# A change to a kernel

A Trainium2 kernel in raw Bass. Each change is traced through the code before it is run; then its result is given, and at the end why.

## The inputs

From the reference program:

~~~python
kernel_name = 'mk_flamingo_gated_d1_seqx_r4_1289a8'
~~~

The reference program's inputs, by name, type and shape:

~~~text
x: float32 [32, 128, 256]
ctx_1024: float32 [32, 128, 256]
g_xattn: float32 [1]
g_ffn: float32 [1]
L0_xattn_w: float32 [1, 1, 256]
L0_xattn_u: float32 [1, 1, 256]
L0_ffn_clip_x: float32 [1]
L0_ffn_clip_down: float32 [1]
L0_ffn_w_gate: float32 [704, 256]
L0_ffn_w_up: float32 [704, 256]
L0_ffn_w_down: float32 [256, 704]
~~~

## The kernel

This version passes the check below.

~~~python
from contextlib import ExitStack
import concourse.bass as bass
from concourse import mybir
ALU = mybir.AluOpType
ACT = mybir.ActivationFunctionType
AX = mybir.AxisListType
F32 = mybir.dt.float32
BF16 = mybir.dt.bfloat16
I8 = mybir.dt.int8
P = 128
QMAX = 127.0
EPS = 1e-5
def wait(engine, semaphore, value):
    if isinstance(value, int) and value <= 0:
        return
    engine.wait_ge(semaphore, value)
def gated_rwkv_ffn(nc, x, ctx_kv, g_xattn, g_ffn, w, u, clip_x, clip_down, w_gate, w_up, w_down, out):
    SEQS, T, C = x.shape
    I = w_gate.shape[0]
    CH = C // P
    GS = 4
    GROUPS = SEQS // GS
    UNIT = GS * T
    GC = GS * C
    TOK = SEQS * T
    KI = I // P
    IR = I - KI * P
    KA = KI + 1
    BT = 1024
    BLOCKS = TOK // BT
    HB = KI * BT + BT // 2
    CK = 8
    CHUNKS = C // CK
    PAIRS = CHUNKS // 2
    CG = C // P
    LAGS = 2 * T - 1
    SLOTS = 6
    BANKS = 6
    HALF = CK * SEQS
    assert T == P and IR == P // 2 and UNIT == 512 and CH == 2 and 2 * HALF == 512 and CG == 2
    with ExitStack() as stack:
        def sb(name, shape, dt=F32):
            return stack.enter_context(nc.sbuf_tensor(name, shape, dt))
        def sem(name):
            return stack.enter_context(nc.semaphore(name))
        x_all = sb("x_all", [P, SEQS * C])
        z_t = sb("z_t", [P, CH, TOK])
        xq = sb("xq", [P, 2, 2, CH, 512], BF16)
        wgT = sb("wgT", [P, CH, KA * P], BF16)
        wuT = sb("wuT", [P, CH, KA * P], BF16)
        wdT = sb("wdT", [P, KA, C], BF16)
        w_scale = sb("w_scale", [P, 2, KA])
        ident = sb("ident", [P, P])
        ident_b = sb("ident_b", [P, P], BF16)
        ones = sb("ones", [P, P])
        flip = sb("flip", [P, P])
        small = sb("small", [P, 64])
        peaks = sb("peaks", [P, GROUPS])
        h_peaks = sb("h_peaks", [P, BLOCKS * KA])
        down_row = sb("down_row", [P, 2, C])
        silu_out = sb("silu_out", [P, 2, BT])
        up_out = sb("up_out", [P, BT])
        hidden = sb("hidden", [P, BLOCKS * HB])
        x8 = sb("x8", [P, 2, CH, 512], I8)
        h8_space = sb("h8_space", [P, 2 * HB // 4])
        WC = KA * C
        w_int = sb("w_int", [P, WC], I8)
        w_intb = sb("w_intb", [P, WC], BF16)
        ekp = hidden[:, 0:2 * SEQS * C]
        ek, pk = [ekp.rearrange("p (c q b) -> p q c b", q=2, b=SEQS)[:, q, :, :] for q in range(2)]
        at = 2 * SEQS * C
        ring = [hidden[:, at + i * GC:at + (i + 1) * GC] for i in range(SLOTS)]
        assert at + SLOTS * GC <= BLOCKS * HB and CK * T == GC
        def lag_tile(j):
            return ring[(GROUPS + j) % SLOTS].rearrange("p (g t) -> p g t", t=T)
        z_all = hidden[:, 0:SEQS * C]
        z_flat = z_t[:, :, :].rearrange("p h n -> p (h n)")
        ez = z_flat.rearrange("p (c b) -> p c b", b=SEQS)
        late = silu_out[:, :, :].rearrange("p s n -> p (s n)")
        den = h8_space[:, WC:WC + 2 * 512].rearrange("p (s n) -> p s n", s=2)
        rden = late[:, 0:2 * 512].rearrange("p (s n) -> p s n", s=2)
        mixed = late[:, 2 * 512:4 * 512].rearrange("p (s c b) -> p s c b", s=2, b=SEQS)
        lnd = up_out[:, 0:512]
        lag_w = late[:, 0:CG * LAGS].rearrange("p (i j) -> p i j", i=CG)
        lag_row = down_row[:, :, :].rearrange("p j c -> p (j c)")[:, 0:LAGS]
        xq_flat = xq[:, :, :, :, :].rearrange("p a b c d -> p (a b c d)").bitcast(F32)
        w_nat = [xq_flat[:, 0:WC], h8_space[:, 0:WC], xq_flat[:, 0:WC]]
        hq = z_flat[:, 0:HB].bitcast(BF16).rearrange("p (s n) -> p s n", s=2)
        ffn = [tile.rearrange("p (s n) -> p s n", s=4) for tile in (z_flat[:, HB:HB + 4 * 512], late)]
        h8 = h8_space[:, :].bitcast(I8).rearrange("p (s n) -> p s n", s=2)
        silu_even = [silu_out[:, 0, :], h8_space[:, 0:BT]]
        up_even = [up_out[:, :], h8_space[:, BT:2 * BT]]
        lag_dram = nc.dram_tensor("lag_w", [P, CG * LAGS], F32, kind="Internal")
        ps = stack.enter_context(nc.psum_tensor("ps", [P, 8, 512], F32))
        TURN = 6
        def z_bank(g):
            return (2, 6, 0)[g % 3]
        def pieces(b):
            return [(k, k + 1) for k in range(KA)] if b == 0 else [(0, KA // 2), (KA // 2, KA)]
        def piece(b, k):
            before = 0 if b == 0 else KA + 2 * (b - 1)
            return before + (k + 1 if b == 0 else 1 + k // (KA // 2))
        EVEN = (KA + 1) // 2
        ODD = KA // 2
        SUMS = TOK // (2 * T)
        dve_sums = [n for n in range(SUMS) if n >= SUMS - 8 and n % 4 >= 2]
        pool_sums = [n for n in range(SUMS) if n not in dve_sums]
        def turned(g):
            return ps[:, 2 * (g % 3):2 * (g % 3) + 2, :].rearrange("p a n -> p (a n)")
        def group(tile, g):
            return tile[:, :, g * GS:(g + 1) * GS]
        names = ["g_x", "g_f", "clx", "cld", "tanh_x", "tanh_f", "sgx", "sgd", "s_x", "inv_x", "s_h", "inv_h",
                 "top", "out_scale"]
        S = {n: small[:, i:i + 1] for i, n in enumerate(names)}
        wu = small[:, 16:16 + 2 * CG]
        down_scale = small[:, 24:26]
        down_inv = small[:, 26:28]
        top_all = small[:, 28:29]
        w_inv = sb("w_inv", [P, 2, KA])
        down_diag = sb("down_diag", [P, CH, P])
        mix_scale = sb("mix_scale", [P, 2, KA])
        bn1 = sb("bn1", [P, GS, 6])
        mv1 = sb("mv1", [P, SEQS, 2])
        ve1 = sb("ve1", [P, GS])
        rs1 = sb("rs1", [P, GS])
        nr1 = sb("nr1", [P, SEQS])
        mr1 = sb("mr1", [P, SEQS])
        bn2 = sb("bn2", [P, SEQS, 2, 6])
        mv2 = sb("mv2", [P, SEQS, 2])
        ve2 = sb("ve2", [P, GS])
        rs2 = sb("rs2", [P, SEQS])
        nr2 = sb("nr2", [P, SEQS])
        mr2 = sb("mr2", [P, SEQS])
        consts = sb("consts", [P, 3, GS])
        s = {n: sem(n) for n in (
            "gate_in", "up_in", "down_in", "g_x_in", "g_f_in", "clx_in", "cld_in", "w_in", "u_in",
            "ones_set", "ident_set", "flip_set", "lags_set", "lag_done", "lag_stored",
            "tanh_done", "clips_done", "prep",
            "w_rec", "w_quant", "w_cast", "w_turned", "w_stored",
            "ctx_back", "ek_done", "pk_done", "ab_done", "den_done", "ln_done", "rden_done", "mix_done", "x1_done",
            "bn1_done", "mv1_done", "ve1_done", "rs1_done", "sc1_done", "ez_done",
            "bn2_done", "mv2_done", "ve2_done", "rs2_done", "sc2_done", "z_done", "zT", "z_kept", "peak_done",
            "top_done", "topT",
            "scale_x", "x8_done", "xq_done", "gate_done", "up_done", "silu_done", "up_kept", "h_even", "h_odd",
            "hpeak_done", "h_top_done", "h_topT", "row_ps",
            "h8_done", "hq_done", "down_done", "ffn_done", "sum_done", "dve_sum_done", "out_done")}
        x_in = [sem(f"x_in{g}") for g in range(GROUPS)]
        ring_in = [sem(f"ring_in{i}") for i in range(SLOTS)]
        weights_in = s["gate_in"], s["up_in"], s["down_in"]
        block = stack.enter_context(nc.Block())
        x_v = x.rearrange("b t c -> t b c")
        ctx_v = ctx_kv.rearrange("b t c -> t b c")
        out_v = out.rearrange("b t c -> t b c")
        def seqs(tile, first, n):
            return tile[:, first * C:(first + n) * C].rearrange("p (b c) -> p b c", c=C)
        def half_bank(j, q):
            return ps[:, j % BANKS, :].rearrange("p (c q b) -> p q c b", q=2, b=SEQS)[:, q, :, :]
        @block.sync
        def _(sp):
            def load_values(name, src):
                sp.dma_start(S[name], src.rearrange("(a b) -> a b", a=1).broadcast_to([P, 1])) \
                    .then_inc(s[name + "_in"], 16)
            def load_ctx(g):
                if g >= SLOTS:
                    sp.wait_ge(s["ctx_back"], g - SLOTS + 1)
                sp.dma_start(ring[g % SLOTS].rearrange("p (b c) -> p b c", c=C),
                             ctx_v[:, g * GS:(g + 1) * GS, :]).then_inc(ring_in[g % SLOTS], 16)
            def load_x(g):
                sp.dma_start(seqs(x_all, g * GS, GS), x_v[:, g * GS:(g + 1) * GS, :]).then_inc(x_in[g], 16)
            def load_lags(j):
                before = GROUPS + j - SLOTS
                if before < GROUPS:
                    sp.wait_ge(s["ctx_back"], before + 1)
                else:
                    sp.wait_ge(s["ab_done"], before - GROUPS + 1)
                src = bass.AP(lag_dram, j * CK * LAGS, [[1, P], [LAGS, CK], [1, T]])
                sp.dma_start(lag_tile(j), src).then_inc(ring_in[(GROUPS + j) % SLOTS], 16)
            def load_weights(m):
                if m < 2:
                    src = (w_gate, w_up)[m]
                    rows = w_nat[m].rearrange("p (k c) -> p k c", c=C)
                    sp.dma_start(rows[:, 0:KI, :],
                                 src[0:KI * P, :].rearrange("(k p) c -> p k c", p=P)).then_inc(weights_in[m], 16)
                    for half in range(2):
                        sp.dma_start(rows[half * IR:(half + 1) * IR, KI, :],
                                     src[KI * P:I, :]).then_inc(weights_in[m], 16)
                else:
                    down, src = w_nat[m].rearrange("p (h i) -> p h i", h=CH), w_down.rearrange("(h p) i -> p h i", p=P)
                    sp.wait_ge(s["w_quant"], 1)
                    sp.dma_start(down[:, :, 0:I], src).then_inc(weights_in[m], 16)
                    sp.dma_start(down[:, :, I:KA * P], src[:, :, KI * P:I]).then_inc(weights_in[m], 16)
            with nc.allow_non_contiguous_dma("256 values, once"):
                sp.dma_start(wu[:, 0:CG], w.rearrange("a b (p i) -> p (a b i)", i=CG)).then_inc(s["w_in"], 16)
                sp.dma_start(wu[:, CG:2 * CG], u.rearrange("a b (p i) -> p (a b i)", i=CG)).then_inc(s["u_in"], 16)
            load_values("g_x", g_xattn)
            for g in range(GROUPS):
                load_x(g)
            for g in range(GROUPS):
                load_ctx(g)
            sp.wait_ge(s["lag_stored"], 16)
            for j in range(CHUNKS):
                load_lags(j)
                if j == 5:
                    load_weights(0)
                if j == 9:
                    load_weights(1)
                if j == 14:
                    load_weights(2)
                if j == 20:
                    load_values("g_f", g_ffn)
                    load_values("clx", clip_x)
                    load_values("cld", clip_down)
            for n in range(SUMS):
                if n in dve_sums:
                    sp.wait_ge(s["dve_sum_done"], dve_sums.index(n) + 1)
                else:
                    sp.wait_ge(s["sum_done"], pool_sums.index(n) + 1)
                sp.dma_start(out_v[:, 2 * n:2 * n + 2, :], seqs(x_all, 2 * n, 2)).then_inc(s["out_done"], 16)
            sp.wait_ge(s["out_done"], 16 * SUMS)
        @block.gpsimd
        def _(pool):
            nc.gpsimd.iota(lag_row[:, 0:T], [[-1, T]], base=T - 2, channel_multiplier=0,
                           allow_small_or_imprecise_dtypes=True).then_inc(s["lags_set"], 1)
            nc.gpsimd.iota(lag_row[:, T:LAGS], [[1, T - 1]], base=0, channel_multiplier=0,
                           allow_small_or_imprecise_dtypes=True).then_inc(s["lags_set"], 1)
            nc.gpsimd.memset(ones[:, :], 1.0).then_inc(s["ones_set"], 1)
            for i, value in enumerate((-0.5, EPS, -1.0)):
                nc.gpsimd.memset(consts[:, i, :], value).then_inc(s["ones_set"], 1)
            pool.wait_ge(s["ones_set"], 4)
            nc.gpsimd.affine_select(out=ident[:, :], in_=ones[:, :], compare_op=ALU.is_equal, fill=0.0, base=0,
                                    pattern=[[-1, P]], channel_multiplier=1).then_inc(s["ident_set"], 1)
            pool.wait_ge(s["ident_set"], 1)
            nc.gpsimd.tensor_copy(ident_b[:, :], ident[:, :]).then_inc(s["ident_set"], 1)
            pool.wait_ge(s["ident_set"], 2)
            nc.gpsimd.affine_select(out=flip[:, :], in_=ones[:, :], compare_op=ALU.is_equal, fill=0.0, base=1 - P,
                                    pattern=[[1, P]], channel_multiplier=1).then_inc(s["flip_set"], 1)
            def rstd1(g):
                pool.wait_ge(s["mv1_done"], g + 1)
                mean, var = mv1[:, g * GS:(g + 1) * GS, 0], mv1[:, g * GS:(g + 1) * GS, 1]
                nr, mr = nr1[:, g * GS:(g + 1) * GS], mr1[:, g * GS:(g + 1) * GS]
                nc.gpsimd.tensor_tensor(ve1[:, :], var, consts[:, 1, :], ALU.add).then_inc(s["ve1_done"], 1)
                pool.wait_ge(s["ve1_done"], g + 1)
                nc.gpsimd.tensor_tensor(rs1[:, :], ve1[:, :], consts[:, 0, :], ALU.pow).then_inc(s["rs1_done"], 1)
                pool.wait_ge(s["rs1_done"], g + 1)
                nc.gpsimd.tensor_tensor(nr, rs1[:, :], consts[:, 2, :], ALU.mult)
                nc.gpsimd.tensor_tensor(mr, rs1[:, :], mean, ALU.mult).then_inc(s["sc1_done"], 1)
            def rstd2(g):
                pool.wait_ge(s["mv2_done"], g + 1)
                mean, var = mv2[:, g * GS:(g + 1) * GS, 0], mv2[:, g * GS:(g + 1) * GS, 1]
                rs, nr, mr = [t[:, g * GS:(g + 1) * GS] for t in (rs2, nr2, mr2)]
                nc.gpsimd.tensor_tensor(ve2[:, :], var, consts[:, 1, :], ALU.add).then_inc(s["ve2_done"], 1)
                pool.wait_ge(s["ve2_done"], g + 1)
                nc.gpsimd.tensor_tensor(rs, ve2[:, :], consts[:, 0, :], ALU.pow).then_inc(s["rs2_done"], 1)
                pool.wait_ge(s["rs2_done"], 2 * g + 1)
                nc.gpsimd.tensor_tensor(nr, rs, consts[:, 2, :], ALU.mult).then_inc(s["rs2_done"], 1)
                pool.wait_ge(s["rs2_done"], 2 * g + 2)
                nc.gpsimd.tensor_tensor(mr, nr, mean, ALU.mult).then_inc(s["sc2_done"], 1)
            def residual(m):
                pool.wait_ge(s["mix_done"], 2 * m + 2)
                xs = x_all[:, :].rearrange("p (b c) -> p b c", c=C)[:, :, 2 * m * CK:2 * (m + 1) * CK]
                nc.gpsimd.tensor_tensor(xs, xs, mixed[:, m % 2, :, :].rearrange("p c b -> p b c"),
                                        ALU.add).then_inc(s["x1_done"], 1)
            for g in range(GROUPS):
                rstd1(g)
            for m in range(PAIRS):
                residual(m)
            for g in range(GROUPS):
                rstd2(g)
            with pool.Fori(0, BLOCKS // 2) as pair:
                b = 2 * pair
                for i in range(2 * EVEN):
                    half, k = i // EVEN, 2 * (i % EVEN)
                    pool.wait_ge(s["silu_done"], KA * (b + half) + k + 3)
                    pool.wait_ge(s["up_kept"], EVEN * (b + 1) + i + 1)
                    nc.gpsimd.tensor_tensor(hidden[:, bass.ds((b + half) * HB + k * BT, BT)], silu_even[i % 2],
                                            up_even[i % 2], ALU.mult).then_inc(s["h_even"], 1)
            for n in pool_sums:
                pool.wait_ge(s["ffn_done"], n + 1)
                xs = x_all[:, n * 2 * C:(n + 1) * 2 * C]
                nc.gpsimd.tensor_tensor(xs, xs, ffn[n // 4 % 2][:, n % 4, :], ALU.add).then_inc(s["sum_done"], 1)
        @block.scalar
        def _(act):
            act.wait_ge(s["g_x_in"], 16)
            nc.scalar.activation(S["tanh_x"], S["g_x"], ACT.Tanh).then_inc(s["tanh_done"], 1)
            nc.scalar.preload_act_table_set("natural_log_exp_and_others")
            def lag_weights():
                act.wait_ge(s["lags_set"], 2)
                act.wait_ge(s["w_in"], 16)
                for i in range(CG):
                    nc.scalar.activation(lag_w[:, i, :], lag_row, ACT.Exp, scale=wu[:, i:i + 1]) \
                        .then_inc(s["lag_done"], 1)
                act.wait_ge(s["u_in"], 16)
                act.wait_ge(s["lag_done"], CG)
                nc.scalar.activation(lag_w[:, :, T - 1], wu[:, CG:2 * CG], ACT.Exp).then_inc(s["lag_done"], 1)
                act.wait_ge(s["lag_done"], CG + 1)
                act.dma_start(lag_dram[:, :], lag_w.rearrange("p i j -> p (i j)")).then_inc(s["lag_stored"], 16)
            def exp_k(g):
                act.wait_ge(s["ctx_back"], g + 1)
                nc.scalar.activation(group(ek, g), turned(g).rearrange("p (b c) -> p c b", c=C), ACT.Exp).then_inc(s["ek_done"], 1)
            def exp_z(g):
                act.wait_ge(s["sc1_done"], g + 1)
                xs = seqs(x_all[:, :], g * GS, GS)
                for i in range(GS):
                    n = g * GS + i
                    last = nc.scalar.activation(ez[:, :, n], xs[:, i, :], ACT.Exp,
                                                scale=nr1[:, n:n + 1], bias=mr1[:, n:n + 1])
                last.then_inc(s["ez_done"], 1)
            def reciprocal(m):
                act.wait_ge(s["den_done"], 2 * m + 2)
                wait(act, s["rden_done"], m)
                nc.scalar.activation(lnd, den[:, m % 2, :], ACT.Ln).then_inc(s["ln_done"], 1)
                act.wait_ge(s["ln_done"], m + 1)
                wait(act, s["mix_done"], 2 * m - 2)
                nc.scalar.activation(rden[:, m % 2, :], lnd, ACT.Exp, scale=-1.0).then_inc(s["rden_done"], 1)
            def normalise(g):
                act.wait_ge(s["sc2_done"], g + 1)
                xs = seqs(x_all[:, :], g * GS, GS)
                for i in range(GS):
                    n = g * GS + i
                    last = nc.scalar.activation(z_all[:, n * C:(n + 1) * C], xs[:, i, :], ACT.Identity,
                                                scale=rs2[:, n:n + 1], bias=mr2[:, n:n + 1])
                last.then_inc(s["z_done"], 1)
            def keep_z(g):
                act.wait_ge(s["zT"], g + 1)
                nc.scalar.activation(z_t[:, :, g * UNIT:(g + 1) * UNIT], ps[:, z_bank(g):z_bank(g) + 2, :],
                                     ACT.Copy).then_inc(s["z_kept"], 1)
            def quantise_weights(m):
                act.wait_ge(s["w_rec"], m + 1)
                cols, parts, inverse = (C, KA, w_inv[:, m, :]) if m < 2 else (KA * P, CH, down_inv)
                for i in range(parts):
                    last = nc.scalar.activation(w_int[:, i * cols:(i + 1) * cols], w_nat[m][:, i * cols:(i + 1) * cols],
                                                ACT.Copy, scale=inverse[:, i:i + 1])
                last.then_inc(s["w_quant"], 1)
            def cast_weights(m):
                act.wait_ge(s["w_quant"], m + 1)
                wait(act, s["w_turned"], m)
                nc.scalar.activation(w_intb[:, :], w_int[:, :], ACT.Copy).then_inc(s["w_cast"], 1)
            def keep_weights(m):
                act.wait_ge(s["w_turned"], m + 1)
                banks = ps[:, TURN:TURN + 2, 0:KA * P // 2].bitcast(BF16)
                dst = (wgT[:, :, :], wuT[:, :, :], wdT[:, :, :].rearrange("p k (h n) -> p h k n", n=P))[m]
                if m == 2:
                    banks = banks.rearrange("p h (k n) -> p h k n", n=P)
                nc.scalar.activation(dst, banks, ACT.Copy).then_inc(s["w_stored"], 1)
            def exp_clips():
                act.wait_ge(s["clx_in"], 16)
                nc.scalar.activation(S["sgx"], S["clx"], ACT.Exp, scale=-1.0).then_inc(s["clips_done"], 1)
                act.wait_ge(s["cld_in"], 16)
                nc.scalar.activation(S["sgd"], S["cld"], ACT.Exp, scale=-1.0).then_inc(s["clips_done"], 1)
            def tanh_ffn():
                nc.scalar.preload_act_table(ACT.Silu)
                act.wait_ge(s["g_f_in"], 16)
                nc.scalar.activation(S["tanh_f"], S["g_f"], ACT.Tanh).then_inc(s["tanh_done"], 1)
            lag_weights()
            AHEAD = 5
            for g in range(GROUPS + AHEAD):
                if g < GROUPS:
                    exp_z(g)
                if g >= AHEAD:
                    exp_k(g - AHEAD)
            act.wait_ge(s["lag_stored"], 16)
            for m in range(PAIRS):
                reciprocal(m)
                if m == 4:
                    quantise_weights(0)
                    cast_weights(0)
                if m == 6:
                    keep_weights(0)
                    quantise_weights(1)
                    cast_weights(1)
                if m == 8:
                    keep_weights(1)
                if m == 9:
                    quantise_weights(2)
                    cast_weights(2)
                if m == 11:
                    keep_weights(2)
                if m == 12:
                    exp_clips()
            tanh_ffn()
            normalise(0)
            for g in range(1, GROUPS):
                normalise(g)
                keep_z(g - 1)
            def cast_x(b, sl):
                for j in range(2):
                    act.wait_ge(s["x8_done"], 2 * b + j + 1)
                    wait(act, s["up_done"], KA * (b - 1))
                    nc.scalar.activation(xq[:, sl, j, :, :], x8[:, j, :, :], ACT.Copy).then_inc(s["xq_done"], 1)
            keep_z(GROUPS - 1)
            cast_x(0, 0)
            for b in range(BLOCKS):
                for k in range(KA):
                    if k == 2 and b + 1 < BLOCKS:
                        cast_x(b + 1, (b + 1) % 2)
                    cols = BT if k < KI else BT // 2
                    banks = [ps[:, 4 * (k % 2) + 2 * m:4 * (k % 2) + 2 * m + 2, :].rearrange("p a n -> p (a n)")[:, 0:cols]
                             for m in range(2)]
                    act.wait_ge(s["gate_done"], KA * b + k + 1)
                    if b == 0 and k == 0:
                        act.wait_ge(s["scale_x"], 1)
                    even = EVEN * b + k // 2
                    if k % 2 == 0:
                        wait(act, s["h_even"], even - 1)
                    else:
                        wait(act, s["h_odd"], ODD * (b + 1) + k // 2)
                    nc.scalar.activation(silu_out[:, 1, 0:cols] if k % 2 else silu_even[even % 2], banks[0],
                                         ACT.Silu, scale=mix_scale[:, 0, k:k + 1]).then_inc(s["silu_done"], 1)
                    if k % 2 == 0:
                        act.wait_ge(s["up_done"], KA * b + k + 1)
                        nc.scalar.activation(up_even[even % 2], banks[1], ACT.Copy,
                                             scale=mix_scale[:, 1, k:k + 1]).then_inc(s["up_kept"], 1)
            for b in range(BLOCKS):
                for k, end in pieces(b):
                    act.wait_ge(s["h8_done"], piece(b, k))
                    if k == 0:
                        wait(act, s["down_done"], 4 * (b - 1))
                    cols = slice(k * BT, min(end * BT, HB))
                    nc.scalar.activation(hq[:, b % 2, cols], h8[:, b % 2, cols], ACT.Copy).then_inc(s["hq_done"], 1)
        @block.vector
        def _(dve):
            prep = [0]
            def link(ins):
                prep[0] += 1
                ins.then_inc(s["prep"], 1)
                dve.wait_ge(s["prep"], prep[0])
            def product(g):
                dve.wait_ge(s["ek_done"], g + 1)
                nc.vector.tensor_tensor(group(pk, g), group(ek, g), turned(g).rearrange("p (b c) -> p c b", c=C),
                                        ALU.mult).then_inc(s["pk_done"], 1)
            def weight_scales(m):
                dve.wait_ge(weights_in[m], 48 if m < 2 else 32)
                rows = w_nat[m].rearrange("p (k c) -> p k c", c=C if m < 2 else KA * P)
                scale, inverse = (w_scale[:, m, :], w_inv[:, m, :]) if m < 2 else (down_scale, down_inv)
                link(nc.vector.tensor_reduce(scale, rows, AX.X, ALU.max, apply_absolute_value=True))
                link(nc.vector.tensor_scalar(scale, scale, 1.0 / QMAX, None, ALU.mult))
                nc.vector.reciprocal(inverse, scale).then_inc(s["w_rec"], 1)
            def stats1(g):
                dve.wait_ge(x_in[g], 16)
                wait(dve, s["mv1_done"], g)
                xs = seqs(x_all[:, :], g * GS, GS)
                for i in range(GS):
                    last = nc.vector.bn_stats(bn1[:, i, :], xs[:, i, :])
                last.then_inc(s["bn1_done"], 1)
                dve.wait_ge(s["bn1_done"], g + 1)
                for i in range(GS):
                    last = nc.vector.bn_aggr(mv1[:, g * GS + i, :], bn1[:, i, :])
                last.then_inc(s["mv1_done"], 1)
            def stats2(n, h):
                return nc.vector.bn_stats(bn2[:, n, h, :], x_all[:, n * C + h * P:n * C + (h + 1) * P])
            def early_stats(first, n):
                dve.wait_ge(s["x1_done"], PAIRS // 2)
                for i in range(first, first + n):
                    stats2(i, 0)
            def late_stats(g):
                dve.wait_ge(s["x1_done"], PAIRS)
                for i in range(GS):
                    last = stats2(g * GS + i, 1)
                last.then_inc(s["bn2_done"], 1)
                dve.wait_ge(s["bn2_done"], g + 1)
                for i in range(GS):
                    last = nc.vector.bn_aggr(mv2[:, g * GS + i, :], bn2[:, g * GS + i, :, :].rearrange("p h n -> p (h n)"))
                last.then_inc(s["mv2_done"], 1)
            def denominator(j):
                dve.wait_ge(s["ab_done"], j + 1)
                if j == 0:
                    dve.wait_ge(s["ez_done"], GROUPS)
                m, i = j // 2, j % 2
                if i == 0:
                    wait(dve, s["ln_done"], m - 1)
                nc.vector.scalar_tensor_tensor(den[:, m % 2, i * HALF:(i + 1) * HALF].rearrange("p (c b) -> p c b", b=SEQS),
                                               ez[:, j * CK:(j + 1) * CK, :], 1.0, half_bank(j, 0),
                                               ALU.add, ALU.mult).then_inc(s["den_done"], 1)
            def mix(j):
                m, i = j // 2, j % 2
                dve.wait_ge(s["rden_done"], m + 1)
                if i == 0:
                    wait(dve, s["x1_done"], m - 1)
                nc.vector.scalar_tensor_tensor(mixed[:, m % 2, i * CK:(i + 1) * CK, :], half_bank(j, 1), S["tanh_x"],
                                               rden[:, m % 2, i * HALF:(i + 1) * HALF].rearrange("p (c b) -> p c b", b=SEQS),
                                               ALU.mult, ALU.mult).then_inc(s["mix_done"], 1)
            def peak_z(g):
                dve.wait_ge(s["z_done"], g + 1)
                nc.vector.tensor_reduce(peaks[:, g:g + 1], z_all[:, g * GC:(g + 1) * GC], AX.X, ALU.max,
                                        apply_absolute_value=True).then_inc(s["peak_done"], 1)
            def sigmoid_clips():
                dve.wait_ge(s["clips_done"], 2)
                for n in ("sgx", "sgd"):
                    link(nc.vector.tensor_scalar(S[n], S[n], 1.0, None, ALU.add))
                    link(nc.vector.reciprocal(S[n], S[n]))
            def down_diagonals():
                for h in range(CH):
                    link(nc.vector.tensor_scalar(down_diag[:, h, :], ident[:, :], down_scale[:, h:h + 1], None,
                                                 ALU.mult))
            for g in range(GROUPS):
                stats1(g)
            for g in range(GROUPS):
                product(g)
            dve.wait_ge(s["tanh_done"], 1)
            denominator(0)
            denominator(1)
            done = 0
            for m in range(PAIRS):
                if m + 1 < PAIRS:
                    denominator(2 * m + 2)
                mix(2 * m)
                if m + 1 < PAIRS:
                    denominator(2 * m + 3)
                mix(2 * m + 1)
                if m == 3:
                    weight_scales(0)
                if m == 5:
                    weight_scales(1)
                if m == 8:
                    weight_scales(2)
                if m == 9:
                    dve.wait_ge(s["ident_set"], 2)
                    down_diagonals()
                if m == 13:
                    sigmoid_clips()
                if m > 9:
                    n = min(6, SEQS - done)
                    early_stats(done, n)
                    done += n
            assert done == SEQS
            late_stats(0)
            late_stats(1)
            for g in range(2, GROUPS):
                late_stats(g)
                peak_z(g - 2)
            peak_z(GROUPS - 2)
            peak_z(GROUPS - 1)
            def global_peak(tile, prefix, quotient, scale, inverse):
                nc.vector.tensor_reduce(S["top"], tile, AX.X, ALU.max,
                                        apply_absolute_value=True).then_inc(s[prefix + "_done"], 1)
                dve.wait_ge(s[prefix + "T"], 1)
                link(nc.vector.tensor_reduce(top_all, ps[:, 4, 0:P], AX.X, ALU.max))
                link(nc.vector.tensor_scalar(scale, top_all, quotient, 1.0 / QMAX, ALU.mult, ALU.mult))
                link(nc.vector.reciprocal(inverse, scale))
            dve.wait_ge(s["peak_done"], GROUPS)
            global_peak(peaks[:, :], "top", S["sgx"], S["s_x"], S["inv_x"])
            nc.vector.sem_inc(s["h_odd"], ODD)
            def quantise_x(b):
                dve.wait_ge(s["z_kept"], 2 * b + 2)
                for j in range(2):
                    nc.vector.tensor_scalar(x8[:, j, :, :], z_t[:, :, bass.ds(b * BT + j * 512, 512)], S["inv_x"], None,
                                            ALU.mult).then_inc(s["x8_done"], 1)
            quantise_x(0)
            nc.vector.tensor_scalar(mix_scale[:, :, :], w_scale[:, :, :], S["s_x"], None, ALU.mult).then_inc(s["scale_x"], 1)
            dve.wait_ge(s["scale_x"], 1)
            def multiply(b, k):
                cols = BT if k < KI else BT // 2
                dve.wait_ge(s["silu_done"], KA * b + k + 3)
                dve.wait_ge(s["up_done"], KA * b + k + 1)
                nc.vector.scalar_tensor_tensor(
                    hidden[:, bass.ds(b * HB + k * BT, cols)],
                    ps[:, 6:8, :].rearrange("p a n -> p (a n)")[:, 0:cols],
                    mix_scale[:, 1, k:k + 1], silu_out[:, 1, 0:cols], ALU.mult, ALU.mult).then_inc(s["h_odd"], 1)
            def peak(b, k):
                cols = BT if k < KI else BT // 2
                if k % 2:
                    dve.wait_ge(s["h_odd"], ODD * (b + 1) + k // 2 + 1)
                else:
                    dve.wait_ge(s["h_even"], EVEN * b + k // 2 + 1)
                nc.vector.tensor_reduce(h_peaks[:, bass.ds(KA * b + k, 1)], hidden[:, bass.ds(b * HB + k * BT, cols)],
                                        AX.X, ALU.max, apply_absolute_value=True).then_inc(s["hpeak_done"], 1)
            def requantise_x(b):
                dve.wait_ge(s["xq_done"], 2 * b)
                quantise_x(b)
            def hidden_block(b, first, last):
                requantise_x(b + 1) if not last else None
                peak(b - 1, 4) if not first else None
                multiply(b, 1)
                peak(b, 0)
                peak(b, 1)
                multiply(b, 3)
                peak(b, 3)
                multiply(b, 5)
                peak(b, 2)
                peak(b, 5)
            hidden_block(0, True, False)
            with dve.Fori(1, BLOCKS - 1) as b:
                hidden_block(b, False, False)
            hidden_block(BLOCKS - 1, False, True)
            peak(BLOCKS - 1, 4)
            dve.wait_ge(s["hpeak_done"], BLOCKS * KA)
            global_peak(h_peaks[:, :], "h_top", S["sgd"], S["s_h"], S["inv_h"])
            def quantise_h(b):
                for k, end in pieces(b):
                    if k == 0:
                        wait(dve, s["hq_done"], piece(b - 2, KA - 1) if b >= 2 else 0)
                    last = min(end * BT, HB)
                    nc.vector.tensor_scalar(h8[:, b % 2, k * BT:last], hidden[:, b * HB + k * BT:b * HB + last],
                                            S["inv_h"], None, ALU.mult).then_inc(s["h8_done"], 1)
            quantise_h(0)
            dve.wait_ge(s["tanh_done"], 2)
            link(nc.vector.tensor_tensor(S["out_scale"], S["s_h"], S["tanh_f"], ALU.mult))
            dve.wait_ge(s["row_ps"], 1)
            for j in range(2):
                link(nc.vector.tensor_scalar(down_row[:, j, :], ps[:, 6, 0:C], S["out_scale"], None, ALU.mult))
            quantise_h(1)
            for b in range(BLOCKS):
                if b + 2 < BLOCKS:
                    quantise_h(b + 2)
                for i in range(4):
                    n = 4 * b + i
                    dve.wait_ge(s["down_done"], n + 1)
                    wait(dve, s["sum_done"], n - 7)
                    nc.vector.tensor_tensor(ffn[b % 2][:, i, :].rearrange("p (j c) -> p j c", c=C),
                                            ps[:, 4 * (b % 2) + i, :].rearrange("p (j c) -> p j c", c=C),
                                            down_row[:, :, :], ALU.mult).then_inc(s["ffn_done"], 1)
                for n in [n for n in dve_sums if n // 4 == b]:
                    dve.wait_ge(s["ffn_done"], n + 1)
                    xs = x_all[:, n * 2 * C:(n + 1) * 2 * C]
                    nc.vector.tensor_tensor(xs, xs, ffn[b % 2][:, n % 4, :], ALU.add).then_inc(s["dve_sum_done"], 1)
        @block.tensor
        def _(pe):
            def reverse(g):
                pe.wait_ge(ring_in[g % SLOTS], 16 * (g // SLOTS + 1))
                wait(pe, s["pk_done"], g - 2)
                for i in range(2):
                    half = slice(i * GC // 2, (i + 1) * GC // 2)
                    last = nc.tensor.matmul(turned(g)[:, half], flip[:, :], ring[g % SLOTS][:, half], start=True, stop=True)
                last.then_inc(s["ctx_back"], 1)
            def accumulate(j):
                n = GROUPS + j
                pe.wait_ge(ring_in[n % SLOTS], 16 * (n // SLOTS + 1))
                if j == 0:
                    pe.wait_ge(s["pk_done"], GROUPS)
                wait(pe, s["mix_done"], j - BANKS + 1)
                for c in range(CK):
                    end = min(c + 2, CK)
                    last = nc.tensor.matmul(ps[:, j % BANKS, c * 2 * SEQS:end * 2 * SEQS], lag_tile(j)[:, c, :],
                                            ekp[:, (j * CK + c) * 2 * SEQS:(j * CK + end) * 2 * SEQS], start=True, stop=True)
                last.then_inc(s["ab_done"], 1)
            def turn_weights(m):
                pe.wait_ge(s["w_cast"], m + 1)
                wait(pe, s["w_stored"], m)
                for h in range(CH):
                    bank = ps[:, TURN + h, 0:KA * P // 2].bitcast(BF16)
                    for k in range(KA):
                        at_ = k * C + h * P if m < 2 else (h * KA + k) * P
                        last = nc.tensor.transpose(bank[:, k * P:(k + 1) * P], w_intb[:, at_:at_ + P], ident_b[:, :])
                last.then_inc(s["w_turned"], 1)
            def turn_z(g):
                pe.wait_ge(s["z_done"], g + 1)
                if g == 1:
                    pe.wait_ge(s["w_stored"], 3)
                wait(pe, s["z_kept"], g - 2)
                for h in range(CH):
                    for i in range(GS):
                        n = g * GS + i
                        last = nc.tensor.transpose(ps[:, z_bank(g) + h, i * T:(i + 1) * T],
                                                   z_all[:, n * C + h * P:n * C + (h + 1) * P], ident[:, :])
                last.then_inc(s["zT"], 1)
            pe.wait_ge(s["flip_set"], 1)
            for g in range(GROUPS):
                reverse(g)
            for j in range(CHUNKS):
                accumulate(j)
                if j == 10:
                    turn_weights(0)
                if j == 14:
                    turn_weights(1)
                if j == 20:
                    turn_weights(2)
            for g in range(GROUPS):
                turn_z(g)
            def every_partition(prefix):
                pe.wait_ge(s[prefix + "_done"], 1)
                nc.tensor.transpose(ps[:, 4, 0:P], S["top"].broadcast_to([P, P]),
                                    ident[:, :]).then_inc(s[prefix + "T"], 1)
            every_partition("top")
            pe.sem_inc(s["up_kept"], EVEN)
            pe.sem_inc(s["silu_done"], 2)
            pe.wait_ge(s["z_kept"], GROUPS - 1)
            def gate_up(b, sl):
                for k in range(KA):
                    for m, wT in ((0, wgT), (1, wuT)):
                        if m == 0:
                            pe.wait_ge(s["silu_done"], KA * b + k + 1)
                        elif k % 2 == 0:
                            pe.wait_ge(s["up_kept"], EVEN * (b + 1) + k // 2)
                        else:
                            pe.wait_ge(s["h_odd"], ODD * (b + 1) + k // 2)
                        for j in range(2):
                            if k == 1 and m == 1 and j == 0:
                                pe.wait_ge(s["z_kept"], GROUPS)
                            if k == 0 and m == 0:
                                pe.wait_ge(s["xq_done"], 2 * b + j + 1)
                            for h in range(CH):
                                dst = ps[:, 4 * (k % 2) + 2 * m + j, :] if k < KI else \
                                    ps[j * IR:(j + 1) * IR, 4 * (k % 2) + 2 * m, :]
                                rows_ = P if k < KI else IR
                                last = nc.tensor.matmul(dst, wT[:, h, k * P:k * P + rows_], xq[:, sl, j, h, :],
                                                        start=(h == 0), stop=(h == CH - 1))
                        last.then_inc(s[("gate_done", "up_done")[m]], 1)
            with pe.Fori(0, BLOCKS, 2) as b:
                for sl in range(2):
                    gate_up(b + sl, sl)
            pe.wait_ge(s["h_odd"], ODD * (BLOCKS + 1))
            every_partition("h_top")
            for h in range(CH):
                last = nc.tensor.matmul(ps[:, 6, h * P:(h + 1) * P], ones[:, :], down_diag[:, h, :], start=True, stop=True)
            last.then_inc(s["row_ps"], 1)
            def down(b, sl):
                for first, end in pieces(b):
                    pe.wait_ge(s["hq_done"], piece(b, first))
                    for i in range(4):
                        if first == 0:
                            wait(pe, s["ffn_done"], 4 * (b - 2) + i + 1)
                        for k in range(first, end):
                            for j in range(2):
                                t = 2 * i + j
                                if k < KI:
                                    lhs, rhs = hq[:, sl, k * BT + t * P:k * BT + (t + 1) * P], wdT[:, k, :]
                                else:
                                    rows_ = slice(IR, P) if t * P >= BT // 2 else slice(0, IR)
                                    col = KI * BT + t * P % (BT // 2)
                                    lhs, rhs = hq[rows_, sl, col:col + P], wdT[rows_, KI, :]
                                last = nc.tensor.matmul(ps[:, 4 * sl + i, j * C:(j + 1) * C], lhs, rhs,
                                                        start=(k == 0 and j == 0), stop=(k == KA - 1),
                                                        skip_group_check=True)
                        if end == KA:
                            last.then_inc(s["down_done"], 1)
            for b in range(BLOCKS):
                down(b, b % 2)
_INS = ['x', 'ctx_1024', 'g_xattn', 'g_ffn', 'L0_xattn_w', 'L0_xattn_u', 'L0_ffn_clip_x', 'L0_ffn_clip_down',
        'L0_ffn_w_gate', 'L0_ffn_w_up', 'L0_ffn_w_down']
def kernel(**inputs):
    import numpy as _np
    import concourse.bacc as _bacc
    from concourse import mybir as _mybir
    from concourse.bass_utils import run_bass_kernel_spmd as _run
    nc = _bacc.Bacc("TRN2", target_bir_lowering=False, num_devices=1)
    arrays, args = {}, []
    for name in _INS:
        a = _np.ascontiguousarray(inputs[name])
        arrays[f"in_{name}"] = a
        args.append(nc.dram_tensor(f"in_{name}", a.shape, _mybir.dt.from_np(a.dtype), kind="ExternalInput").ap())
    out = nc.dram_tensor("out_0", arrays["in_x"].shape, _mybir.dt.float32, kind="ExternalOutput").ap()
    gated_rwkv_ffn(nc, *args, out)
    r = _run(nc, [arrays], core_ids=[0])
    return r.results[0]["out_0"]
~~~

## The check

Each version is built for the chip and then run in the instruction-level simulator with its race detector on. The run must end, and the outputs must be finite and agree with the reference within bounds. A version can fail by a data race, a semaphore race, a deadlock, NaN or inf, wrong values, a read of memory that it has not written, or a refusal by the build. The simulator fills memory that was never written with NaN and refuses most reads of bytes that still belong to an earlier tile.

## Change 1, to the kernel above

~~~diff
--- before.py
+++ after.py
@@ -194,12 +194,14 @@
                 sp.dma_start(wu[:, CG:2 * CG], u.rearrange("a b (p i) -> p (a b i)", i=CG)).then_inc(s["u_in"], 16)
             load_values("g_x", g_xattn)
             for g in range(GROUPS):
-                load_x(g)
-            for g in range(GROUPS):
                 load_ctx(g)
+                if g >= SLOTS - 2:
+                    load_x(g - SLOTS + 2)
             sp.wait_ge(s["lag_stored"], 16)
             for j in range(CHUNKS):
                 load_lags(j)
+                if j < 4:
+                    load_x(GROUPS - 4 + j)
                 if j == 5:
                     load_weights(0)
                 if j == 9:
@@ -355,9 +357,9 @@
             AHEAD = 5
             for g in range(GROUPS + AHEAD):
                 if g < GROUPS:
-                    exp_z(g)
+                    exp_k(g)
                 if g >= AHEAD:
-                    exp_k(g - AHEAD)
+                    exp_z(g - AHEAD)
             act.wait_ge(s["lag_stored"], 16)
             for m in range(PAIRS):
                 reciprocal(m)
@@ -493,9 +495,9 @@
                     link(nc.vector.tensor_scalar(down_diag[:, h, :], ident[:, :], down_scale[:, h:h + 1], None,
                                                  ALU.mult))
             for g in range(GROUPS):
+                product(g)
+            for g in range(GROUPS):
                 stats1(g)
-            for g in range(GROUPS):
-                product(g)
             dve.wait_ge(s["tanh_done"], 1)
             denominator(0)
             denominator(1)
~~~

### Trace

1. The diff, in order.
   - Sync queue: `load_x(g)` for all g no longer precedes `load_ctx`. `load_x(0..3)` now follow `load_ctx(4..7)`, and `load_x(4..7)` follow `load_lags(0..3)`. This touches `x_all`, the `ring` slots, `x_in[g]` and `ring_in[i]`.
   - Scalar queue: in the `AHEAD` loop, `exp_k(g)` now leads and `exp_z(g - AHEAD)` trails. This touches `ek`, `ez`, PSUM banks 0-5 (`turned`), `ctx_back`, `sc1_done`, `ek_done` and `ez_done`.
   - Vector queue: the `product` loop now precedes the `stats1` loop. This touches `pk`, `bn1`, `mv1`, `pk_done`, `bn1_done` and `mv1_done`.

2. Sizes. `2 * HALF == 512` with CK = 8 gives SEQS = 32, so GROUPS = 8, CHUNKS = 32 and PAIRS = 16. SLOTS = 6 and AHEAD = 5.

3. Sync hunk: can a moved load wait on something that needs it? `load_ctx(0..5)` have no wait. `load_x(0)` is issued after `load_ctx(4)`, and `load_x(1)` after `load_ctx(5)`. `load_ctx(6)` waits for `ctx_back` >= 1 and `load_ctx(7)` for >= 2.
   `reverse(0)`, `reverse(1)` and `reverse(2)` wait only on `ring_in` (and `flip_set` once), because `wait(pe, s["pk_done"], g - 2)` returns for values <= 0. So both loads go out, with `load_x(2)` and `load_x(3)` after them.

4. `sp.wait_ge(s["lag_stored"], 16)` is met by `lag_weights()`, which needs `lags_set`, `w_in`, `u_in` and the earlier `g_x_in`. All of those come from work issued before this wait, and `lag_weights()` precedes the `AHEAD` loop. This wait closes.

5. `load_lags(j)` for j = 0..5 waits for `ctx_back` >= j + 3, so `load_x(4)` sits behind `ctx_back` 3 and `load_x(7)` behind `ctx_back` 6. `reverse(5)` needs `pk_done` >= 3, so the x loads now depend on early products. Those products need `ek_done` 1 to 3, which the first Scalar trips supply without any x. There is no cycle through these loads alone.

6. Reads of `x_all` after the move: does each still wait for its own load? `stats1(g)` has `dve.wait_ge(x_in[g], 16)`, one semaphore per group with one load each. `exp_z(g)` reads behind `sc1_done`, which follows `mv1_done`, which follows that wait. The read order is sound.

7. Scalar trips by hand.
   - g = 0..4: `exp_k(0)` to `exp_k(4)`, each waiting for `ctx_back` >= g + 1.
   - g = 5: `exp_k(5)`, then `exp_z(0)`.
   - g = 6: `exp_k(6)`, then `exp_z(1)`.
   - g = 7: `exp_k(7)`, then `exp_z(2)`.
   - g = 8..12: `exp_z(3)` to `exp_z(7)`.

   The first five `exp_k` can run: `reverse(3)` waits for `pk_done` 1, `reverse(4)` for 2 and `reverse(5)` for 3, and the matching products follow from `ek_done` 1, 2 and 3. PSUM reuse of `turned(g % 3)` is therefore still held by `pk_done`.

8. Can `exp_z(0)` at g = 5 be satisfied? It executes `act.wait_ge(s["sc1_done"], g + 1)`, that is >= 1. The only increment of `sc1_done` is in `rstd1`, and `rstd1(0)` starts with `pool.wait_ge(s["mv1_done"], g + 1)`, that is >= 1. The only increment of `mv1_done` is the last `bn_aggr` of `stats1`, on the Vector queue.

9. On the Vector queue `stats1(0)` now stands after `product(0)` to `product(7)`. `product(6)` executes `dve.wait_ge(s["ek_done"], g + 1)`, that is >= 7. After g = 5 on Scalar, only `exp_k(0)` to `exp_k(5)` have been issued, so `ek_done` reaches 6 at most. The seventh increment is `exp_k(6)`, at trip g = 6, behind the waiting `exp_z(0)`.

10. The cycle is Scalar at `sc1_done` >= 1, GpSimd at `mv1_done` >= 1, and Vector at `ek_done` >= 7, whose increment lies behind Scalar's own wait. The Trainium skill's PSUM page states that the ScalarE, VectorE and GpSimdE queues are strict FIFO, so no queue can step past its wait. The old order had no such cycle: `stats1` waited only on `x_in` and its own semaphores, never on Scalar.

11. What else might be met first? `ek` and `pk` occupy the first part of `hidden` and the ring slots lie beyond `2 * SEQS * C`, so the early products do not touch ring data. `ring` reuse waits on `ctx_back`. `ez` is in `z_t`, and no `exp_z` runs before the stall. `bn1` and `mv1` keep their waits. No operand shape or engine changes, so no build rule is touched, and no unordered access or unwritten read appears before the stall.

12. The fault is certain on every schedule: Scalar stops at `exp_z(0)`, Vector at `product(6)` and GpSimd at `rstd1(0)`. TensorE and sync run dry behind them. The forecast is a deadlock, before any output is stored.

Verdict before the run: it deadlocks (chance of passing: 2 in 100).

### Result

The version deadlocked.

~~~text
DeadlockException: Deadlock detected!
simulate(): machine quiescent with 74 timeline(s) still parked — deadlock:
  core 0 I-1622: parked on SemWait { wait: SyncWait { sync_type: semaphore, id: 125, ant_name: Some("pk_done"), wait_mode: sem_ge_imm, wait_value: Some(8), wait_reg: None }, receive_overhead_ns: 29 }
  core 0 I-198: parked on SemWait { wait: SyncWait { sync_type: semaphore, id: 133, ant_name: Some("mv1_done"), wait_mode: sem_ge_imm, wait_value: Some(1), wait_reg: None }, receive_overhead_ns: 35 }
[cut]
~~~

## Trying a fix

Steps 8 to 10 found it. The parked `mv1_done` wait for 1 is `rstd1(0)`, and the `pk_done` wait for 8 is `accumulate(0)`; the message is cut after these. Every `exp_k` must precede `exp_z(0)`; changing `AHEAD` does this while keeping all three moved orders.

~~~diff
--- before.py
+++ after.py
@@ -355,5 +355,5 @@
                 nc.scalar.activation(S["tanh_f"], S["g_f"], ACT.Tanh).then_inc(s["tanh_done"], 1)
             lag_weights()
-            AHEAD = 5
+            AHEAD = GROUPS
             for g in range(GROUPS + AHEAD):
                 if g < GROUPS:
~~~

With `AHEAD = GROUPS` Scalar issues eight `exp_k` before `exp_z(0)`. `ek_done` can reach 8, all products finish, and `stats1` then feeds `rstd1` and `exp_z`. The last x loads need only `ctx_back` 6, which needs no x. `denominator(0)` still waits for `ez_done` 8, and `residual` follows it, so `x_all` and `ez` stay ordered. No buffer or count grows. A hidden race elsewhere is the small remaining risk. Chance of passing: 94 in 100.

The patched version passed the check.

The run confirms that the cycle is gone; it was not run on a chip. The patch cures the fault, giving up the alternation of `exp_z` with later `exp_k`. Vector could instead run `stats1(0)` before `product(6)` and `stats1(1)` before `product(7)`, which is untested. The forecast's "need only `ctx_back` 6" is false: `sp.wait_ge(s["lag_stored"], 16)` also precedes those loads. No hunk was tested alone.

## Why change 1 failed

The code's own wait order decides the case, with the statement on the Trainium skill's PSUM page that the ScalarE, VectorE and GpSimdE queues are strict FIFO. Before the change `stats1` stood ahead of `product` and needed nothing from Scalar, so an early `exp_z` was safe. A chip following these waits would hang too (not run).

The trace in hindsight. Steps 8 to 10 decided it and hold. Step 12 names the three stops rightly, but its "run dry" is inexact: TensorE has finished its reverses and waits in `accumulate(0)` for `pk_done` 8, and sync waits in `load_lags(6)` for `ab_done` 1, both with instructions left. The result also agrees with step 11, since the stall is what the message reports and no earlier race or unwritten read is. The patched version passed with the sync hunk unaltered, as steps 3 to 6 led one to expect.

To carry over. When a change reorders loops on two in-order queues that feed each other, run the interleaving trip by trip: here the lead of `exp_k` over `exp_z` had to cover every `product` placed ahead of the first `stats1`.
